# A change to a kernel

A Trainium2 kernel in raw Bass. Each change is traced through the code before it is run; then its result is given, and at the end why.

## The inputs

From the reference program:

~~~python
kernel_name = 'mk_flamingo_gated_d1_seqx_r2_c77b94'
~~~

The reference program's inputs, by name, type and shape:

~~~text
x: float32 [2, 2048, 512]
ctx_1024: float32 [2, 77, 512]
g_xattn: float32 [1]
g_ffn: float32 [1]
L0_xattn_Wq: float32 [512, 512]
L0_xattn_Wk: float32 [512, 512]
L0_xattn_Wv: float32 [512, 512]
L0_xattn_Wo: float32 [512, 512]
L0_ffn_w_gate: int32 [1536, 512]
L0_ffn_w_up: int32 [1536, 512]
L0_ffn_w_down: int32 [512, 1536]
~~~

## The kernel

This version passes the check below. Parts that the changes do not touch are left out, as marked.

~~~python
import concourse.bass as bass
from concourse import mybir
from contextlib import ExitStack
def flamingo_gated_block(
    nc: bass.Bass,
    x: bass.AP,
    x_t: bass.AP,
    ctx_t: bass.AP,
    g_xattn: bass.AP,
    g_ffn: bass.AP,
    wq_t: bass.AP,
    wk_t: bass.AP,
    wv_t: bass.AP,
    wo_t: bass.AP,
    w_gate_t: bass.AP,
    w_up_t: bass.AP,
    w_down_t: bass.AP,
    w_var: bass.AP,
    x_mid: bass.AP,
    out: bass.AP,
):
    f32, f32r, i32 = mybir.dt.float32, mybir.dt.float32r, mybir.dt.int32
    ALU = mybir.AluOpType
    ACT = mybir.ActivationFunctionType
    AX = mybir.AxisListType
    P = 128
    B, SQ, D = x.shape
    SK = ctx_t.shape[1] // B
    HID = w_gate_t.shape[1]
    H, HD = 16, 32
    SCALE = HD ** -0.5
    NEG = -1e30
    EPS = 1e-5
    W_SCALE = 1.0 / 127.0
    KD = D // P
    TT = 4
    TB = TT * P
    NB = B * SQ // TB
    BPB = SQ // TB
    HG = P // HD
    G = H // HG
    GK = HG * SK
    UH = H // 2
    HK = UH * SK
# ... lines 45 to 50 stand in the diff
    EXACT = 2.0 ** 10
    NP = NB // 2
    WARM, BRIDGE = 8, 3
    FIRST = (2, 3, 0, 1)
    PT = 2 * TT
    KH = KD // 2
    HH = MH // 2
    NT = B * SQ // P
    x_f = x.rearrange("b s d -> (b s) d").rearrange("(n t p) d -> n p t d", p=P, t=TT)
    xt_f = x_t.rearrange("(k p) (n c) -> n p k c", p=P, c=TB)
    out_f = out.rearrange("b s d -> (b s) d").rearrange("(n t p) d -> n p t d", p=P, t=TT)
    out_t = out.rearrange("b s d -> (b s) d").rearrange("(n p) d -> n p d", p=P)
    mid_t = x_mid.rearrange("(n p) d -> n p d", p=P)
    mid_f = x_mid.rearrange("(n t p) d -> n p t d", p=P, t=TT)
    gate_f = w_gate_t.rearrange("(k p) (i j h) -> i j p k h", p=P, j=2, h=P)
    up_f = w_up_t.rearrange("(k p) (i j h) -> i j p k h", p=P, j=2, h=P)
    down_f = w_down_t.rearrange("(i k p) d -> i p k d", p=P, k=2)
    var_f = w_var.rearrange("(i j) p f -> i j p f", j=2)
    A21, A22, A11, A12, S1, S2, S3, S4 = range(8)
    B11, B21, B22, T1, T2, T3, T4, B12 = range(8)
    def t_base(n):
        return 12 * n
    M_Q1 = 4
    def m_base(n):
        return M_Q1 + 4 + 12 * (n - 1) - (4 if isinstance(n, int) and n == NB else 0)
    def h_base(n):
        return 8 + 8 * (n - 1)
    T_P2 = t_base(NB)
    M_LAST = m_base(NB)
    M_P2 = M_LAST + 8
    H_LAST = h_base(NB - 1) + 4
    ctx = ExitStack()
    with ctx:
        def sb(name, shape, dt=f32, where=ctx):
            return where.enter_context(nc.sbuf_tensor(name, shape, dt))
        def sem(name):
            return ctx.enter_context(nc.semaphore(name))
        ident = sb("ident", [P, P])
        causal = sb("causal", [P, HG, SK])
        ident_r = sb("ident_r", [P, P], f32r)
        causal_r = sb("causal_r", [P, HG, SK], f32r)
        gates = sb("gates", [P, 2])
        gate_t = sb("gate_t", [P, 2])
        gate_ffn = sb("gate_ffn", [P, 1])
        bn = sb("bn", [P, TT, 6])
        mv = sb("mv", [P, TT, 2])
        rstd = sb("rstd", [P, TT])
        q_scale = sb("q_scale", [P, TT])
        half = sb("half", [P, TT])
        minus = sb("minus", [P, UH])
        mx = sb("mx", [P, 2, H])
        nmx = sb("nmx", [P, 2, UH])
        den = sb("den", [P, 2, H])
        rden = sb("rden", [P, 2, H])
        w_parts = MH + MH // 2
        w_max = sb("w_max", [P, w_parts])
        w_top = sb("w_top", [P, 1])
        wide_f = sb("wide_f", [1, 1])
        wide = sb("wide", [1, 1], i32)
        bn2 = sb("bn2", [P, PT, 6])
        mv2 = sb("mv2", [P, PT, 2])
        rstd2 = sb("rstd2", [P, PT])
        nmean2 = sb("nmean2", [P, PT])
        with ExitStack() as a0:
            wv_stage = sb("wv_stage", [P, KD, D], f32, a0)
            wq = sb("wq", [P, 2, KD, D], f32r, a0)
            xT = sb("xT", [P, 2, KD, TB], f32r, a0)
            x_ln = sb("x_ln", [P, TT, D], f32, a0)
            raw = sb("raw", [P, 2, 2, KD, P], i32, a0)
        with ExitStack() as a5:
            sb("gap4", [P, 3 * KD * D + 2 * KD * TB + TT * D], f32, a5)
            v_late = sb("v_late", [P, NV, P], f32, a5)
        with ExitStack() as a1:
            stage = sb("stage", [P, 8, KH, P], f32r, a1)
        with ExitStack() as a2:
            wide_gu = sb("wide_gu", [P, KD, 2, HID], f32, a2)
        with ExitStack() as a3:
            xv = sb("xv", [P, 7, 2, KH, TB], f32r, a3)
        with ExitStack() as a4:
            xy = sb("xy", [P, 7, 2, KH, TB], f32, a4)
        sb("region_a", [P, 3 * KD * D + 2 * KD * TB + TT * D + 4 * KD * P])
        with ExitStack() as b1:
            e = sb("e", [P, 2, H, SK], f32, b1)
            V = sb("V", [P, B, 2, NV, P], f32r, b1)
            K = sb("K", [P, B, 2, G, GK], f32r, b1)
            qT = sb("qT", [P, 2, G, TB], f32r, b1)
        with ExitStack() as b2:
# ... lines 138 to 145 left out
            sb("gap1", [P, 2 * H * SK + 2 * NV * P - 10 * TB], f32, b2)
            x2 = sb("x2", [P, PT, D], f32, b2)
            b12 = sb("b12", [P, KH, TB], f32, b2)
            sb("gap2", [P, 2 * G * GK + 2 * NV * P - PT * D - KH * TB], f32, b2)
# ... lines 150 to 156 left out
        sb("region_b", [P, 2 * H * SK + 2 * B * NV * P + 2 * B * G * GK + 2 * G * TB])
# ... lines 158 to 167 left out
        with ExitStack() as d0:
            v_keys = sb("v_keys", [P, B, D], f32, d0)
            v_first = sb("v_first", [P, NV, P], f32, d0)
            ctx_stage = sb("ctx_stage", [P, KD, B * SK], f32, d0)
# ... lines 172 to 183 left out
        psum = ctx.enter_context(nc.psum_tensor("psum", [P, 8, 512], f32))
        s_bank = [psum[:, 0:2, :], psum[:, 2:4, :]]
# ... lines 186 to 258 left out
        def v_places():
            places = []
            for odd in range(2):
                for c in range(3):
                    start = CS[2 * odd + c]
                    for j in range(HG):
                        first = (odd * HG + j) * SK
                        lo = max(first, start)
                        hi = min(first + SK, start + (SH if 2 * odd + c == 2 else P))
                        if lo < hi:
                            places.append((odd, c, j, lo - start, lo - first, hi - lo))
# ... lines 270 to 290 left out
        def _(sp):
# ... lines 292 to 337 left out
            for k in range(KD // 2):
                sp.dma_start(wq_stage[:, k, :], wq_t[k * P:(k + 1) * P, :]).then_inc(wq_in[k], 16)
# ... lines 340 to 343 left out
            sp.dma_start(wv_stage[:, :, :], wv_t.rearrange("(k p) n -> p k n", p=P)).then_inc(wv_in, 16)
            sp.dma_start(x_res[:, :, :], wo_t.rearrange("(k p) n -> p k n", p=P)).then_inc(wo_in, 16)
# ... lines 346 to 348 left out
            for b in range(B):
# ... lines 350 to 354 left out
                for odd, c, j, row, key, rows in V_PLACES:
                    sp.dma_start(to[row:row + rows, :, odd, c, j * HD:(j + 1) * HD],
                                 of[key:key + rows, :, odd, j * HD:(j + 1) * HD]).then_inc(v_in[b], 16)
# ... lines 358 to 427 left out
        def _(pool):
# ... lines 429 to 441 left out
            nc.gpsimd.memset(K[:, :, :, :, :].bitcast(f32), 0.0).then_inc(k_zero, 1)
# ... lines 443 to 461 left out
            def weigh(n, t, u):
                rden_ready, p_ready = ((rden0_ready, p0_ready), (rden1_ready, p1_ready))[u]
                hs = slice(u * UH, (u + 1) * UH)
                pool.wait_ge(rden_ready, 4 * n + t + 1)
                nc.gpsimd.tensor_tensor(e[:, t % 2, hs], e[:, t % 2, hs],
                                        rden[:, t % 2, hs].unsqueeze(2).to_broadcast([P, UH, SK]),
# ... lines 468 to 472 left out
            nc.gpsimd.affine_select(out=causal[:, :, :], in_=causal[:, :, :], compare_op=ALU.is_ge, fill=NEG, base=0,
                                    pattern=[[0, HG], [-1, SK]], channel_multiplier=1).then_inc(mask_built, 1)
            nc.gpsimd.tensor_copy(ident_r[:, :], ident[:, :]).then_inc(consts_ready, 1)
            pool.wait_ge(mask_built, 1)
            nc.gpsimd.tensor_copy(causal_r[:, :, :], causal[:, :, :]).then_inc(consts_ready, 1)
# ... lines 478 to 500 left out
            for j in range(2):
                pool.wait_ge(w_hi, KD + j + 1)
                ks = slice(2 * j, 2 * j + 2)
# ... lines 504 to 547 left out
            def rstd_ahead(i):
                c = slice((i % 2) * TT, (i % 2 + 1) * TT)
# ... lines 550 to 563 left out
            def normalise_first(i):
                c = slice(TT * i, TT * i + TT)
# ... lines 566 to 612 left out
        def _(act):
            for k in range(KD // 2, KD):
                act.dma_start(wq_stage[:, k, :], wq_t[k * P:(k + 1) * P, :]).then_inc(wq_in[k], 16)
            act.dma_start(wk_stage[:, :, :], wk_t.rearrange("(k p) n -> p k n", p=P)).then_inc(wk_in, 16)
# ... lines 617 to 623 left out
            def k_high(m):
                act.wait_ge(k_full, FIRST.index(m) + 1)
                for j in range(HG):
                    rows = slice(j * HD, (j + 1) * HD)
                    last = nc.scalar.activation(K[rows, :, 0, m, j * SK:(j + 1) * SK],
                                                psum[rows, m, 0:B * SK].rearrange("p (b s) -> p b s", b=B),
# ... lines 630 to 654 left out
            def exp1(n, t, between=None):
                act.wait_ge(nmx_ready, 4 * n + t + 1)
                for h in range(UH):
                    last = nc.scalar.activation(
                        e[:, t % 2, UH + h, :], s_bank[1][:, h // HG, (h % HG) * SK:(h % HG + 1) * SK], ACT.Exp,
# ... lines 660 to 678 left out
            def query0(i):
                m_high(i, i, qT[:, 0, FIRST[i], :])
# ... lines 681 to 684 left out
            def first_block():
                def p(t, r):
                    p_high(0, t, r, 3 * t + r)
                def q(m):
                    m_high(M_Q1 + m, m, qT[:, 0, m, :])
# ... lines 690 to 719 left out
            def step(n, query):
# ... lines 721 to 733 left out
                def q(m):
                    if query:
                        m_high(q_at + m, m, qT[:, 0, m, :])
# ... lines 737 to 857 left out
        def _(dve):
# ... lines 859 to 873 left out
            def p_low(n, t, r, at):
                c = slice(t * P, (t + 1) * P)
                first, parts = P_PARTS[r]
                rr = slice(first, first + parts)
# ... lines 878 to 884 left out
            def q_low(hi_count, m):
                m_low(hi_count, m, qT[:, 1, m, :], qT[:, 0, m, :])
            def unit(u):
                return s_bank[u][:, :, 0:GK].rearrange("p g (h k) -> p g h k", h=HG)
            def shift0(n, t):
# ... lines 890 to 892 left out
                for g in range(2):
                    last = nc.vector.tensor_tensor(
                        e[:, t % 2, g * HG:(g + 1) * HG, :], unit(0)[:, g],
                        mx[:, t % 2, g * HG:(g + 1) * HG].unsqueeze(2).to_broadcast([P, HG, SK]), ALU.subtract)
# ... lines 897 to 925 left out
            def k_low(m):
                dve.wait_ge(k_hi, FIRST.index(m) + 1)
                for j in range(HG):
                    rows = slice(j * HD, (j + 1) * HD)
                    c = slice(j * SK, (j + 1) * SK)
                    last = nc.vector.tensor_tensor(K[rows, :, 1, m, c],
                                                   psum[rows, m, 0:B * SK].rearrange("p (b s) -> p b s", b=B),
                                                   K[rows, :, 0, m, c].bitcast(f32), ALU.subtract)
# ... lines 934 to 943 left out
            def query0(i):
                m_low(i + 1, i, qT[:, 1, FIRST[i], :], qT[:, 0, FIRST[i], :])
# ... lines 946 to 966 left out
            def first_block():
                def p(t, r):
                    p_low(0, t, r, 3 * t + r)
                def v_copy(b):
                    dve.wait_ge(vk_full, b + 1)
                    nc.vector.tensor_copy(v_keys[0:SK, b], t_bank[b][0:SK, :]).then_inc(vk_free, 1)
# ... lines 973 to 1245 left out
                result(p, 1, 0)
                result(p, 1, 1)
                if more:
                    form(p + 1, T2)
                    form(p + 1, T3)
                result(p, 1, 2)
                if more:
                    xv_low(p + 1, B21, b21_at)
                    form(p + 1, T4)
                result(p, 1, 3)
                if more:
                    xv_low(p + 1, B22, b22_at)
                for t in range(4, PT):
                    result(p, 1, t)
            for p in range(NP):
                pair(p, p + 1 < NP)
            with dve.If(too_wide(dve)):
                dve.wait_ge(wide_raw_in, 32)
                nc.vector.tensor_copy(wide_gu[:, :, :, :].rearrange("p k j h -> p (k j h)"), wide_raw[:, :])\
                    .then_inc(wide_converted, 1)
                dve.wait_ge(wide_raw_in, 48)
                nc.vector.tensor_copy(wide_d[:, :, :].rearrange("p m d -> p (m d)"), wide_raw[:, 0:MH * D])\
                    .then_inc(wide_converted, 1)
                with dve.Fori(0, NT) as n:
                    dve.wait_ge(wide_x_in, 16 * n + 16)
                    nc.vector.bn_stats(bn[:, 0, :], wide_x[:, :]).then_inc(wide_bn, 1)
                    dve.wait_ge(wide_bn, n + 1)
                    dve.sem_inc(dve_passed, 1)
                    nc.vector.bn_aggr(mv[:, 0, :], bn[:, 0, :]).then_inc(wide_stats, 1)
                    dve.wait_ge(wide_rstd, n + 1)
                    nc.vector.tensor_scalar(wide_xh[:, :], wide_x[:, :], mv[:, 0, 0:1], rstd[:, 0:1],
                                            ALU.subtract, ALU.mult).then_inc(wide_normed, 1)
                    dve.wait_ge(wide_t, n + 1)
                    nc.vector.tensor_copy(wide_xT[:, :, :].rearrange("p k n -> p (k n)"), t_bank[0][:, :])\
                        .then_inc(wide_xt_ready, 1)
                    for m in range(MH):
                        dve.wait_ge(wide_tanh, MH * n + m + 1)
                        nc.vector.scalar_tensor_tensor(wide_th[:, m % 2, :], wide_th[:, m % 2, :], 1.0,
                                                       psum[:, 2 * (m % 2), 0:P], ALU.add, ALU.mult)\
                            .then_inc(wide_silu, 1)
                        dve.wait_ge(wide_silu, MH * n + m + 1)
                        nc.vector.tensor_tensor(wide_h[:, m, :], wide_th[:, m % 2, :],
                                                psum[:, 2 * (m % 2) + 1, 0:P], ALU.mult).then_inc(wide_hid, 1)
                    dve.wait_ge(wide_down, n + 1)
                    nc.vector.scalar_tensor_tensor(wide_x[:, :], m_bank[0][:, :], gate_ffn[:, 0:1], wide_x[:, :],
                                                   ALU.mult, ALU.add).then_inc(wide_result, 1)
        @block.tensor
        def _(pe):
            def product(dst, terms):
                for j, (stat, mov) in enumerate(terms):
                    last = nc.tensor.matmul(dst, stat, mov, start=(j == 0), stop=(j == len(terms) - 1))
                return last
            CROSS = ((0, 0), (1, 0), (0, 1))
            def t_wait(i, always=False):
                if always or not (isinstance(i, int) and i < 2):
                    pe.wait_ge(t_free, i - 1)
            def m_wait(i):
                if not (isinstance(i, int) and i < 2):
                    pe.wait_ge(m_free, i - 1)
            def transpose_p(n, t, r, at):
                if r < 2:
                    pe.wait_ge((p0_ready, p1_ready)[r], 4 * n + t + 1)
                t_wait(t_base(n) + at)
                rows = e[:, t % 2].rearrange("p h k -> p (h k)")
                first, parts = P_PARTS[r]
                for j in range(parts):
                    u, c = divmod(first + j, CU)
                    start = u * HK + CS[c]
                    last = nc.tensor.transpose(t_bank[at % 2][:, j * P:(j + 1) * P], rows[:, start:start + P],
                                               ident[:, :])
                last.then_inc(t_full, 1)
            def query(i, m):
                m_wait(i)
                product(m_bank[m % 2][:, :],
                        [(wq[:, a, k, m * P:(m + 1) * P], xT[:, c, k, :]) for k in range(KD) for a, c in CROSS]
                        ).then_inc(m_full, 1)
            def score_unit(n, t, u, b, masked, rows=None):
                if rows is not None:
                    pe.wait_ge(m_free, rows)
                if isinstance(n, int) and n == 0 and t == 0:
# ... lines 1326 to 1337 stand in the diff
                score_unit(n, t, 1, b, masked, rows[1])
            def values(i, m, b, split):
                pe.wait_ge(t_free, split)
                m_wait(i)
                product(m_bank[m % 2][:, :],
                        [(V[:, B - 1 - b, a, 3 * m + c, :], pT[:, d, CU * (m // 2) + 2 * (m % 2) + c, :])
                         for c in range(3) for a, d in CROSS]
                        ).then_inc(m_full, 1)
            def project(i, t):
                m_wait(i)
                product(m_bank[t % 2][:, :],
                        [(aT[:, a, m, t * P:(t + 1) * P], wo[:, c, m, :]) for m in range(G) for a, c in CROSS]
                        ).then_inc(m_full, 1)
            pe.wait_ge(const_step, 2)
            def keys(m):
                product(psum[:, m, 0:B * SK],
                        [(wk_stage[:, k, m * P:(m + 1) * P], ctx_stage[:, k, :]) for k in range(KD)]
                        ).then_inc(k_full, 1)
            def turn(q, j):
                bank, half_of, k0 = {B11: (b11_at, 0, 0), B12: (b12_at, 1, 0),
                                     B22: (b22_at, 1, KH), B21: (b21_at, 0, KH)}[j]
                last_i = MH * q - 1
                if q:
                    pe.wait_ge(x2_normed, PT * (q - 1) + TT * (half_of + 1))
                else:
                    pe.wait_ge(x2_normed0, TT * (half_of + 1))
                if j == B11:
                    if q:
                        pe.wait_ge(silu1_done, last_i)
                        pe.wait_ge(c11_done, last_i)
                    else:
                        pe.wait_ge(exp1_done, 4 * NB)
                        pe.wait_ge(s0_shifted, 4 * NB)
                if j == B12 and q:
                    pe.wait_ge(c12_done, last_i)
                    pe.wait_ge(c11_done, last_i + 1)
                if j == B22:
                    if q:
                        pe.wait_ge(c12_done, last_i + 1)
                        pe.wait_ge(silu1_done, last_i + 1)
                    else:
                        pe.wait_ge(t_free, T_P2)
                if j == B21:
                    pe.wait_ge(xb_lo, nth(XB_ORDER, q, B11))
                    pe.wait_ge(v_formed, nth(FORMED, q, T1))
                for k in range(KH):
                    for t in range(TT):
                        last = nc.tensor.transpose(psum[:, bank + k, t * P:(t + 1) * P],
                                                   x2[:, half_of * TT + t, (k0 + k) * P:(k0 + k + 1) * P], ident[:, :])
                last.then_inc(xb_full, 1)
            def idle_products(count):
                for _ in range(count):
                    nc.tensor.matmul(t_bank[0][:, 0:P], ident[:, :], ident[:, :], start=True, stop=True)
            idle_products(WARM)
            pe.wait_ge(avg_ready, 1)
            for k in range(KD):
                pe.wait_ge(wq_in[k], 16)
                last = nc.tensor.matmul(t_bank[1][:, :], avg[:, :], wq_stage[:, k, :], start=k == 0, stop=k == KD - 1)
            last.then_inc(wq_mean, 1)
            idle_products(BRIDGE)
            pe.wait_ge(ctx_in, 16)
            pe.wait_ge(wk_in, 16)
            for m in FIRST:
                keys(m)
            for k in range(KD):
                pe.wait_ge(w_split, k + 1)
                pe.wait_ge(x_lo, k + 1)
                for i in range(2):
                    m = FIRST[i]
                    for a, c in CROSS:
                        last = nc.tensor.matmul(m_bank[i][:, :], wq[:, a, k, m * P:(m + 1) * P], xT[:, c, k, :],
                                                start=k == 0 and a + c == 0, stop=k == KD - 1 and c == 1)
                    if k == KD - 1:
                        last.then_inc(m_full, 1)
            pe.wait_ge(consts_ready, 2)
            def first_block():
                def p(t, r):
                    transpose_p(0, t, r, 3 * t + r)
                def q(m):
                    query(M_Q1 + m, m)
                def batch_values(b_of):
                    product(t_bank[b_of][0:SK, :],
                            [(ctx_stage[:, k, b_of * SK:(b_of + 1) * SK], wv_stage[:, k, :])
                             for k in range(KD)]).then_inc(vk_full, 1)
                def unit(t, u, rows=None):
                    score_unit(0, t, u, 0, t == 0, rows)
# ... lines 1424 to 1454 left out
            def step(n, b, b_before, masked, more):
# ... lines 1456 to 1463 left out
                scores(n, 0, b, masked, (base - 2, base))
# ... lines 1465 to 1517 left out
            def strassen(i, bank, w, v, full, start):
                if i % MH == 0:
                    xv_low_ready(pe, i // MH, v)
                terms = [(ring[:, i % 3, w - A22, k, :], xv[:, v, a, k, :]) for k in range(KH) for a in range(2)]
                for j, (stat, mov) in enumerate(terms):
                    last = nc.tensor.matmul(psum[:, bank, :], stat, mov, start=start and j == 0,
                                            stop=j == len(terms) - 1, skip_group_check=not start)
# ... lines 1525 to 1548 left out
            def p4(i):
                pe.wait_ge(a3_done, i + 1)
                strassen(i, set_a[i % 2], A22, T4, p4_full, False)
            def p3(i):
                pe.wait_ge(c22_done, i + 1)
                strassen(i, set_c[i % 2], S4, B22, p3_full, False)
            def down(p, h, t, slots=range(HH)):
                i = M_P2 + 16 * p + PT * h + t
                if slots[0] == 0:
                    m_wait(i)
                h_lo = (h1_lo, h2_lo)[t // TT]
                for m in slots:
                    if t % TT == 0:
                        pe.wait_ge(h_lo, MH * p + HH * h + m + 1)
                    for a in range(2):
                        last = nc.tensor.matmul(m_bank[t % 2][:, :],
                                                hT[:, a, m, t // TT, (t % TT) * P:(t % TT + 1) * P],
                                                w_d[:, HH * h + m, :], start=m == 0 and a == 0, stop=m == HH - 1 and a == 1)
                if slots[-1] == HH - 1:
                    last.then_inc(m_full, 1)
            def pair(p, more):
                last = MH * p + MH - 1
                for m in range(MH):
                    i = MH * p + m
                    p1(i)
                    p2(i)
                    if m:
                        p4(i - 1)
                    p6(i)
                    if m:
                        p3(i - 1)
                    p5(i)
                    p7(i)
                    if m == HH:
                        if p == 0:
                            pe.wait_ge(rd_used, HH)
                        for t in range(PT):
                            down(p, 0, t)
                if more:
                    turn(p + 1, B11)
                    turn(p + 1, B12)
                p4(last)
                p3(last)
                down(p, 1, 0, range(HH - 1))
                down(p, 1, 1, range(HH - 1))
                if not more:
                    pe.wait_ge(w_top_done, 1)
                    pe.wait_ge(c11_done, last)
                    nc.tensor.transpose(psum[0:1, set_b[0], 0:P], w_top[:, :], ident[:, :]).then_inc(w_top_row, 1)
                down(p, 1, 0, range(HH - 1, HH))
                down(p, 1, 1, range(HH - 1, HH))
                if more:
                    turn(p + 1, B22)
                    turn(p + 1, B21)
                for t in range(2, PT):
                    down(p, 1, t)
            for p in range(NP):
                pair(p, p + 1 < NP)
            with pe.If(too_wide(pe)):
                with pe.Fori(0, NT) as n:
                    pe.wait_ge(wide_normed, n + 1)
                    for k in range(KD):
                        last = nc.tensor.transpose(t_bank[0][:, k * P:(k + 1) * P], wide_xh[:, k * P:(k + 1) * P],
                                                   ident[:, :])
                    last.then_inc(wide_t, 1)
                    pe.wait_ge(wide_xt_ready, n + 1)
                    for m in range(MH):
                        if m >= 2:
                            pe.wait_ge(wide_hid, MH * n + m - 1)
                        for j in range(2):
                            last = product(psum[:, 2 * (m % 2) + j, 0:P],
                                           [(wide_gu[:, k, j, m * P:(m + 1) * P], wide_xT[:, k, :])
                                            for k in range(KD)])
                        last.then_inc(wide_gu_full, 1)
                    pe.wait_ge(wide_hid, MH * n + MH)
                    product(m_bank[0][:, :], [(wide_h[:, m, :], wide_d[:, m, :]) for m in range(MH)])\
                        .then_inc(wide_down, 1)
def kernel(**inputs):
    import numpy as np
    import concourse.bacc as bacc
    from concourse.bass_utils import run_bass_kernel_spmd as run
    def t(name):
        return np.ascontiguousarray(np.asarray(inputs[name]).T)
    c = np.asarray(inputs["ctx_1024"])
    x = np.ascontiguousarray(inputs["x"])
    arrays = {
        "x": x,
        "x_t": np.ascontiguousarray(x.reshape(-1, x.shape[2]).T),
        "ctx_t": np.ascontiguousarray(c.reshape(-1, c.shape[2]).T),
        "g_xattn": np.ascontiguousarray(np.broadcast_to(np.asarray(inputs["g_xattn"]).reshape(1, 1), (128, 1))),
        "g_ffn": np.ascontiguousarray(np.broadcast_to(np.asarray(inputs["g_ffn"]).reshape(1, 1), (128, 1))),
        "wq_t": t("L0_xattn_Wq"), "wk_t": t("L0_xattn_Wk"), "wv_t": t("L0_xattn_Wv"), "wo_t": t("L0_xattn_Wo"),
        "w_gate_t": t("L0_ffn_w_gate"), "w_up_t": t("L0_ffn_w_up"), "w_down_t": t("L0_ffn_w_down"),
    }
    nc = bacc.Bacc("TRN2", target_bir_lowering=False, num_devices=1,
                   dynamic_dma_scratch_size=1024)
    args = [nc.dram_tensor(n, a.shape, mybir.dt.from_np(a.dtype), kind="ExternalInput").ap() for n, a in arrays.items()]
    args.append(nc.dram_tensor("w_var", (12, 128, 7 * 2 * 128), mybir.dt.float32, kind="Internal").ap())
    args.append(nc.dram_tensor("x_mid", (x.shape[0] * x.shape[1], x.shape[2]), mybir.dt.float32, kind="Internal").ap())
    args.append(nc.dram_tensor("out", x.shape, mybir.dt.float32, kind="ExternalOutput").ap())
    flamingo_gated_block(nc, *args)
    r = run(nc, [arrays], core_ids=[0])
    return r.results[0]["out"]
~~~

## The check

Each version is built for the chip and then run in the instruction-level simulator with its race detector on. The run must end, and the outputs must be finite and agree with the reference within bounds. A version can fail by a data race, a semaphore race, a deadlock, NaN or inf, wrong values, a read of memory that it has not written, or a refusal by the build. The simulator fills memory that was never written with NaN and refuses most reads of bytes that still belong to an earlier tile.

## Change 1, to the kernel above

~~~diff
--- before.py
+++ after.py
@@ -45,6 +45,7 @@
     SH = 2 * (GK - 2 * P)
     CS = [0, P, 2 * P, 2 * P + SH, 3 * P + SH]
     CU = len(CS)
+    HP = P // 2
     NC = 2 * CU
     NV = 3 * G
     MH = HID // P
@@ -1326,12 +1327,21 @@
                     pe.wait_ge(k_split, 4 - 2 * u)
                 else:
                     pe.wait_ge((s0_shifted, exp1_done)[u], 4 * n + t)
-                for g in range(2):
-                    m = 2 * u + g
-                    terms = [(qT[:, a, m, t * P:(t + 1) * P], K[:, b, c, m, :]) for a, c in CROSS]
-                    if masked:
-                        terms.append((ident_r[:, :], causal_r[:, :, :].rearrange("p h k -> p (h k)")))
-                    last = product(s_bank[u][:, g, 0:GK], terms)
+                if masked:
+                    for g in range(2):
+                        nc.tensor.matmul(s_bank[u][:, g, 0:GK], ident_r[:, :],
+                                         causal_r[:, :, :].rearrange("p h k -> p (h k)"), start=True, stop=False)
+                for turned in range(2):
+                    for a, c in CROSS:
+                        for half_of in range(2):
+                            g = half_of ^ turned
+                            m = 2 * u + g
+                            rows = slice(half_of * HP, half_of * HP + HP)
+                            keys_of = slice(half_of * 2 * SK, (half_of + 1) * 2 * SK)
+                            last = nc.tensor.matmul(s_bank[u][:, g, keys_of], qT[rows, a, m, t * P:(t + 1) * P],
+                                                    K[rows, b, c, m, keys_of],
+                                                    start=not masked and a + c == 0, stop=c == 1,
+                                                    skip_group_check=masked)
                 last.then_inc((s0_full, s1_full)[u], 1)
             def scores(n, t, b, masked, rows=(None, None)):
                 score_unit(n, t, 0, b, masked, rows[0])
~~~

### Trace

1. Inventory.
   - Hunk 1 adds the integer `HP = P // 2` = 64.
   - Hunk 2 rewrites the body of `score_unit`. The two full-height products per unit, into `s_bank[u][:, g, 0:GK]`, become twelve matmuls. Each contracts 64 partitions of `qT` and `K` and writes `2*SK` columns of bank `2*u+g`.
   - If `masked`, two full-height mask matmuls come first, one per bank. The waits before the body and the increment of `s0_full`/`s1_full` after it keep their places.

2. Does the smaller contraction drop terms? `K` is zeroed by `nc.gpsimd.memset(K[...].bitcast(f32), 0.0)`. `k_high` and `k_low` then write only `K[rows, :, ., m, j*SK:(j+1)*SK]` with `rows = slice(j*HD, (j+1)*HD)`, which makes it block diagonal. Half 0 takes partitions 0 to 63, which are j = 0 and 1, and columns 0 to 2·SK. Half 1 takes partitions 64 to 127, which are j = 2 and 3, and columns 2·SK to 4·SK = GK. The dropped quadrants are products with zero. All nonzero terms and all GK columns are covered, so the sum is the same up to rounding.

3. Names. `rows` is reused inside `score_unit`, where it is also a parameter. Its only parameter use, `if rows is not None: pe.wait_ge(m_free, rows)`, runs before the loops. `scores` reads `rows[1]` in its own scope. `half_of` and `keys_of` are locals, and `half_of` does not touch the buffer `half`. The rebinding is harmless.

4. Operands. Stationary `qT[rows, a, m, t*P:(t+1)*P]` is [64, 128] and moving `K[rows, b, c, m, keys_of]` is [64, 2·SK], both f32r. They start together at partition 0 or 64, which are legal row starts. The output has 128 partitions starting at 0 and stays within one 2 KiB bank, since GK columns already fitted. `2*SK` is even. The memory and start rules hold; nothing printed shows a further f32r limit.

5. Order of one unmasked unit, u = 0, as (matmul, row tile, bank):
   - turned 0, (a,c) = (0,0): M1 rows 0, bank 0, start; M2 rows 64, bank 1, start.
   - (1,0): M3 rows 0, bank 0; M4 rows 64, bank 1.
   - (0,1): M5 rows 0, bank 0, stop; M6 rows 64, bank 1, stop.
   - turned 1: M7 rows 0, bank 1, start; M8 rows 64, bank 0, start; M9 bank 1; M10 bank 0; M11 bank 1, stop; M12 bank 0, stop.

6. Does a start flag clear a group that is still open? M7 clears the written bits of all of bank 1 (the Trainium skill's PSUM page: bits over the whole 2 KiB bank, data kept). The earlier group there, columns 2·SK to 4·SK, ended with M6 and nothing adds to it again. M8 likewise follows M5 in bank 0. M9 and M11 find the bits set by M7, and M10 and M12 those set by M8. The data stays correct.

7. Masked unit. The mask matmul writes all GK columns with `start=True`, setting all their bits. The twelve others have start false because `not masked` is false, so each column range gets mask plus three products. `skip_group_check=masked` covers the interleaved stops. The mask once came last and now comes first. Its inputs are ready under `pe.wait_ge(consts_ready, 2)`, which is placed before `first_block`. With NEG = -1e30, adding small scores afterwards leaves masked entries hugely negative and the others at 0 + score, so values survive here too.

8. Readers. `then_inc` hangs on M12. Matmuls complete in program order on TensorE, as the skill states for packed tiles, so an increment on the last one covers both banks. The waits on `s0_shifted`/`exp1_done` still come before the first write, which is now possibly the mask. VectorE and ScalarE remain excluded from the banks during the unit.

9. Can two TensorE writes meet in one bank? M1 and M2 are on different row tiles and run together about 4 ns apart, but into banks 0 and 1. The pairs M3/M4 and M5/M6 are the same. The swap is different: M6 uses rows 64 and bank 1, and the next instruction M7 uses rows 0 and bank 1. M7's row tile is freed by M5, while M6 started only just after M5 and is still streaming. No wait, full-height matmul or other bank stands between M6 and M7.

10. Does queue order close that? The Trainium skill's PSUM page says different row tiles cannot access one PSUM bank at the same time, that software must keep them apart, and that the overlap raises PSUM_COLLISION. It also states that sums are silently wrong at small widths. Disjoint columns do not help, because the conflict is per bank × quadrant and both write all four quadrants. In-order start and end do not separate them in time. M8 against M7 is on different banks, and M8 against M5 has M6 and M7 between. The exposed pair is M6/M7, in every unit with u = 0 or 1.

11. Unit edges. M12 (rows 64, bank 0) is followed by another unit on other banks, a full-height product or a transpose. Full height occupies both row tiles. Masked start: the mask for g = 1 is full height and is followed by M1 in bank 0 on rows 0, so it is the same array rows and is serialised. Only the swap inside a unit is exposed.

12. Weighing. Values, bits, names, start flags and semaphores all hold, and no wait was removed. The one fault found is the pair M6/M7: two row tiles writing one bank with nothing ordering them but the queue. It would be met at the first score unit. What stays uncertain is whether the race detector models row tiles of TensorE or treats its queue as ordered; in the latter case the version would pass. The forecast is a PSUM bank conflict, held with moderate confidence.

Verdict before the run: it fails with a data race (chance of passing: 45 in 100).

### Result

The version failed with a data race.

~~~text
PsumBankConflict: PSUM bank conflict (core 0): PE WRITE(psum) and the earlier PE WRITE(psum) both use PSUM bank 3, partitions 0-31, and nothing orders them: the earlier instruction is PE instruction #67 and engine PE is only synchronized with PE instructions through #55. PSUM collision: two Tensor Engine matmuls from different row tiles (stationary operands at SBUF partitions 64 and 0, tiling mode 64x128) write the same PSUM bank quadrant (partitions 0-127 and 0-127) without ordering. The PE array runs different row tiles of one tiling mode concurrently; on trn2 this is NRT error 1004 (PSUM_COLLISION) at 4 or more fp32 columns per matmul and silently wrong sums at 1-2 columns.
Prior Instruction I-5115 :  PE Matmult out=[dt.float32@psum_set+1690:[[4096, 128], [1, 154]]] in=[dt.float32r@K_set+317702:[[4928, 64], [1, 154]], dt.float32r@qT_set+263680:[[4096, 64], [1, 128]]] start_tensor_calc=False stop_tensor_calc=True tile_size=(64, 128) tile_position=(64, 0) 
Current Instruction I-5116 :  PE Matmult out=[dt.float32@psum_set+1536:[[4096, 128], [1, 154]]] in=[dt.float32r@K_set+924:[[4928, 64], [1, 154]], dt.float32r@qT_set+1536:[[4096, 64], [1, 128]]] start_tensor_calc=False stop_tensor_calc=False tile_size=(64, 128) tile_position=(0, 0) 
~~~

## Trying a fix

Steps 9 and 10 found it: M6 and M7. Prior I-5115 is M6 (rows 64, offset 1690), current I-5116 is M7 (rows 0, offset 1536), bank 3, so u = 1, g = 1. A completion wait at the swap must order them, and M5 before M8.

~~~diff
--- before.py
+++ after.py
@@ -185,4 +185,5 @@
         psum = ctx.enter_context(nc.psum_tensor("psum", [P, 8, 512], f32))
         s_bank = [psum[:, 0:2, :], psum[:, 2:4, :]]
+        unit_turned = [sem("unit0_turned"), sem("unit1_turned")]
         t_bank = [psum[:, 4, :], psum[:, 5, :]]
         m_bank = [psum[:, 6, :], psum[:, 7, :]]
@@ -1333,4 +1334,7 @@
                                          causal_r[:, :, :].rearrange("p h k -> p (h k)"), start=True, stop=False)
                 for turned in range(2):
+                    if turned:
+                        last.then_inc(unit_turned[u], 1)
+                        pe.wait_ge(unit_turned[u], 4 * n + t + 1)
                     for a, c in CROSS:
                         for half_of in range(2):
~~~

M6 increments its unit's own semaphore, and TensorE waits for it before M7. Matmuls complete in order, so M5 is finished too. The count 4 * n + t + 1 assumes one unit per u, n and t, as the existing waits do. New risks are two more semaphores against a total not printed, and a fault in the accumulation groups hidden so far. Both look smaller than the chance of a pass. Chance of passing: 84 in 100.

The patched version stopped with an error in the simulator.

~~~text
RuntimeError: Attempt to read from psum tensor psum but that data is in the middle of an accumulation group. 
~~~

### A second try, on top of the first

The bank conflict is gone, and a fault that it hid now shows. The message names the tensor psum but no bank or instruction. In a masked unit the mask matmul opens a group over columns 0 to GK with start=True, stop=False. The twelve products that follow carry skip_group_check=masked, so most likely their stop=c == 1 closes nothing in the check's records. The softmax then reads a unit whose group is still open. The change moved the mask from last place, where product stopped it, to first. The printed strassen shows a form that passes: a group closed by its own stop, then products with start false and skip_group_check. The mask matmul must close its group likewise. In unmasked units each half has its own start and stop.

~~~diff
--- before.py
+++ after.py
@@ -1332,5 +1332,5 @@
                     for g in range(2):
                         nc.tensor.matmul(s_bank[u][:, g, 0:GK], ident_r[:, :],
-                                         causal_r[:, :, :].rearrange("p h k -> p (h k)"), start=True, stop=False)
+                                         causal_r[:, :, :].rearrange("p h k -> p (h k)"), start=True, stop=True)
                 for turned in range(2):
                     if turned:
~~~

The stop flag clears no written bits, so the products still add to the mask, and the group is closed before the softmax reads. The Trainium skill's PSUM page says that the flag has no observable effect on the chip. The semaphores stay as in the first try. The risk is that the open group belongs to an unmasked unit, where the second half starts in a bank whose first half is finished. That looks less likely. Chance of passing: 84 in 100.

The patched version passed the check.

The passing run confirms that the wait at the swap orders the two row tiles and that the mask group has to be closed for the read; the patched version was not run on a chip. The semaphore hunk cures the fault and gives up the overlap across the swap, while both row tiles stay in use within each half. The `stop` hunk changes only the group record: it quiets the check and leaves what the chip computes as it was. The semaphore hunk did not pass alone, and the `stop` hunk was not run alone. Two points of the tries rest on left-out lines: that each u, n and t has exactly one unit, issued in the order of the count, and that `strassen` is first called with start true, since the printed calls `p4` and `p3` pass `False`.

## Why change 1 failed

The Trainium skill's PSUM page gives the rule: different row tiles may not access one bank at the same time, and software must order them. Before the change each score product was full height, so no second row tile existed. The second rule is the simulator's: a group that is open in the check's records must be closed there before it is read. `product` used to stop it. A chip is harmed by the first fault: the page measured error 1004 at 4 or more columns.

The trace in hindsight. The forecast was right. Steps 9 and 10 decided it, with the pair met at u = 1 instead of the u = 0 worked in step 5, and in a masked unit, since M7 has `start_tensor_calc=False`. The wait `4 - 2 * u` suggests that u = 1 is likely issued first.

The result settles step 12's doubt: the checker does model row tiles.

Step 7 took `skip_group_check=masked` to cover the interleaved stops and did not ask what closes the mask's own group. The first fault hid that one until the first try was run.

Step 10's dismissal of M8 against M5 ("has M6 and M7 between") was not put to the test by the message. Instructions in between are only queue order; the wait in the patched version orders that pair too. Step 11's claim about what follows M12 rested on left-out lines of the block order.

To carry over. When a full-height matmul is split into row tiles, list row tile and PSUM bank for each pair that only queue order separates, consecutive or not, above all where the loop swaps banks. Disjoint columns and queue order do not separate two row tiles of one tiling mode in one bank quadrant. When a group's order changes as well, check which matmul closes it before the read.
